# A change to a kernel

A Trainium2 kernel in raw Bass. Each change is traced through the code before it is run; then its result is given, and at the end why.

## The inputs

From the reference program:

~~~python
kernel_name = 'mk_macaron_d1_jaxref_r8_27e66d'
~~~

The reference program's inputs, by name, type and shape:

~~~text
L0_attn_x: float32 [8, 256, 256]
L0_attn_w_q: float32 [256, 256]
L0_attn_w_k: float32 [256, 256]
L0_attn_w_v: float32 [256, 256]
L0_attn_w_o: float32 [256, 256]
L0_attn_gate: float32 [1]
L0_attn_memories: float32 [4, 256, 256]
L0_attn_memory_norms: float32 [4, 256]
L0_ffn_w_gate: float32 [256, 64]
L0_ffn_w_shared_up: float32 [256, 128]
L0_ffn_w_shared_down: float32 [64, 256]
L0_ffn_w_up: float32 [64, 256, 64]
L0_ffn_w_down: float32 [64, 32, 256]
~~~

## The kernel

This version passes the check below. Parts that the changes do not touch are left out, as marked.

~~~python
from contextlib import ExitStack, contextmanager
import concourse.bass as bass
from concourse import mybir
F32 = mybir.dt.float32
BF16 = mybir.dt.bfloat16
U32 = mybir.dt.uint32
ALU = mybir.AluOpType
ACT = mybir.ActivationFunctionType
AX = mybir.AxisListType
P = 128
B, T, C = 8, 256, 256
N = B * T
NT = N // P
CC = C // P
E, H, HS = 64, 32, 64
# ... lines 16 to 25 stand in the diff
MEM = 4
CLIP = 1e-6
UNITS = 12
Q_SLOTS = (0, 0, 1, 1, 0, 2)
K_SLOTS = (0, 1, 0, 1, 2, 0)
STACK = HD * len(Q_SLOTS)
def need(eng, sem, count):
    if not (isinstance(count, int) and count <= 0):
        eng.wait_ge(sem, count)
class Own:
    def __init__(self, eng, sem):
        self.eng, self.sem, self.base, self.n = eng, sem, 0, 0
    def mark(self, ins):
        ins.then_inc(self.sem, 1)
        self.n += 1
    def settle(self):
        self.eng.wait_ge(self.sem, self.base + self.n)
    def link(self, ins):
        self.mark(ins)
        self.settle()
    @contextmanager
    def loop(self, start, end, per):
        total = self.base + self.n
        with self.eng.Fori(start, end) as i:
            self.base, self.n = i * per + (total - start * per), 0
# ... lines 51 to 57 stand in the diff
            return ctx.enter_context(nc.sbuf_tensor(name, shape, dt))
        def sem(name):
            return ctx.enter_context(nc.semaphore(name))
# ... lines 61 to 68 stand in the diff
        wsd = sb("wsd", [HS, C])
        wup = sb("wup", [P, CC, E, 2 * H])
        wdn = sb("wdn", [P, NG, C])
        X = sb("X", [P, NT, C])
        st = sb("st", [P, NT, 6])
        mean = sb("mean", [P, NT])
# ... lines 75 to 81 stand in the diff
        sh1 = sb("sh1", [P, HS])
        sh = sb("sh", [P, 2, HS])
        shT = sb("shT", [HS, 2, P])
        top8 = sb("top8", [P, 8])
# ... lines 86 to 98 stand in the diff
        hbig = [sb(f"hbig{u}", [P, EG * P]) for u in range(2)]
# ... lines 100 to 106 stand in the diff
        gt = sb("gt", [P, 4])
        mean_w = sb("mean_w", [P, P])
        causal = sb("causal", [P, 4, P], BF16)
        xn = sb("xn", [P, 2, C])
        xT2 = sb("xT2", [P, CC, T])
        qT = sb("qT", [P, CC * T])
        kT = sb("kT", [P, CC * T])
        rest = [sb(f"rest{w}", [P, CC * T]) for w in range(2)]
        part = [sb(f"part{w}", [P, 3, CC * T], BF16) for w in range(2)]
# ... lines 116 to 122 stand in the diff
        sigma = [sb(f"sigma{u}", [P, CC, T]) for u in range(2)]
        raw = sb("raw", [P, 2, MEM])
        rawc = sb("rawc", [P, 2, MEM])
        rel = sb("rel", [P, MEM])
# ... lines 127 to 129 left out
        memo = sb("memo", [P, 2, C])
        negmax = [sb(f"negmax{u}", [P, 4]) for u in range(2)]
        Pr = [sb(f"Pr{u}", [P, 512]) for u in range(2)]
        PT = [sb(f"PT{u}", [P, 512]) for u in range(2)]
        rl = sb("rl", [P, 2, NHEAD])
        mix = sb("mix", [P, 2, C])
        mixT = sb("mixT", [P, CC, T])
        x_loaded, w_loaded = sem("x_loaded"), sem("w_loaded")
        const_set, const_ready = sem("const_set"), sem("const_ready")
        dve_own = sem("dve_own")
# ... lines 140 to 153 stand in the diff
            sem("up_psum"), sem("eg_ready"), sem("h_ready"), sem("hT_psum"), sem("hT_ready"))
        y_psum, ya_ready, yb_ready = sem("y_psum"), sem("ya_ready"), sem("yb_ready")
        acc_set = [sem("acc_set0"), sem("acc_set1")]
        acc_done = [sem("acc_done0"), sem("acc_done1")]
        fin_loaded = [sem(f"fin_loaded{c}") for c in range(4)]
        summed, stored = sem("summed"), sem("stored")
        aw_loaded, gate_exp, gate_ready = sem("aw_loaded"), sem("gate_exp"), sem("gate_ready")
        xn2_ready, xT2_psum, xT2_ready = sem("xn2_ready"), sem("xT2_psum"), sem("xT2_ready")
        q_psum, q_ready, k_psum, k_ready, v_psum, v_ready = (
            sem("q_psum"), sem("q_ready"), sem("k_psum"), sem("k_ready"), sem("v_psum"), sem("v_ready"))
        expq_ready, sigma_ready = sem("expq_ready"), sem("sigma_ready")
        pool_own = sem("pool_own")
        thirds_ready, thirds_stored = sem("thirds_ready"), sem("thirds_stored")
        stacked = [sem("stacked0"), sem("stacked1")]
        raw_psum, raw_ready, rel_psum, rel_ready, wm_ready = (
            sem("raw_psum"), sem("raw_ready"), sem("rel_psum"), sem("rel_ready"), sem("wm_ready"))
        mem_psum, mem_used = sem("mem_psum"), sem("mem_used")
        s_psum, max_ready, p_ready, pt_psum, pt_ready, pv_done = (
            sem("s_psum"), sem("max_ready"), sem("p_ready"), sem("pt_psum"), sem("pt_ready"), sem("pv_done"))
        mix_ready, mixT_psum, mixT_ready, wo_psum, wo_used = (
            sem("mix_ready"), sem("mixT_psum"), sem("mixT_ready"), sem("wo_psum"), sem("wo_used"))
# ... lines 175 to 201 stand in the diff
                    for c in range(3):
# ... lines 203 to 229 stand in the diff
                    tiles = slice(4 * c, 4 * c + 4)
                    sp.dma_start(X[:, tiles, :], acc_t[0][:, tiles, :]).then_inc(fin_loaded[c], 16)
                    sp.dma_start(fin[:, tiles, :], acc_t[1][:, tiles, :]).then_inc(fin_loaded[c], 16)
            def stack(b, u):
                for w, (name, slots) in enumerate(((QS, Q_SLOTS), (KS, K_SLOTS))):
                    sp.wait_ge(thirds_ready, 2 * b + w + 1)
                    if u_first(b):
                        pass
                    else:
                        sp.wait_ge(stacked[u], (b - u) * (8 * 2 * len(Q_SLOTS)))
                    for k in range(3):
                        sp.dma_start(thirds[u, w, k].rearrange("(c p) t -> p c t", p=P),
                                     part[w][:, k, :].rearrange("p (c t) -> p c t", c=CC)).then_inc(thirds_stored, 16)
                    sp.wait_ge(thirds_stored, (2 * b + w + 1) * 48)
                    if not u_first(b):
                        sp.wait_ge(s_psum, (b - 1) * UNITS)
                    for s_, k in enumerate(slots):
                        sp.dma_start(name[u][HD * s_:HD * s_ + HD, :, :],
                                     thirds[u, w, k].rearrange("(h d) t -> d h t", d=HD)).then_inc(stacked[u], 16)
            def u_first(b):
                return isinstance(b, int) and b < 2
# ... lines 251 to 256 stand in the diff
                    attention_()
            for c in range(4):
                sp.wait_ge(summed, NT * (layers - 1) + 4 * c + 4)
                tiles = slice(4 * c, 4 * c + 4)
                sp.dma_start(out_t[:, tiles, :], X[:, tiles, :]).then_inc(stored, 16)
            sp.wait_ge(stored, 64)
# ... lines 263 to 269 stand in the diff
                g.memset(V[u][:], 1.0).then_inc(const_ready, 1)
# ... lines 271 to 281 stand in the diff
            pool.wait_ge(pool_own, 1)
            g.affine_select(out=causal[:], in_=causal[:], compare_op=ALU.is_ge, fill=-1e9, base=0,
                            pattern=[[0, 4], [-1, P]], channel_multiplier=1).then_inc(const_ready, 1)
# ... lines 285 to 319 stand in the diff
                    pool.wait_ge(thirds_stored, b * 96 - 48 + 48 * w)
                base = 1 + 8 * b + 4 * w
                g.tensor_copy(part[w][:, 0, :], src[:]).then_inc(pool_own, 1)
                pool.wait_ge(pool_own, base + 1)
                g.tensor_tensor(rest[w][:], src[:], part[w][:, 0, :], ALU.subtract).then_inc(pool_own, 1)
                pool.wait_ge(pool_own, base + 2)
                g.tensor_copy(part[w][:, 1, :], rest[w][:]).then_inc(pool_own, 1)
                pool.wait_ge(pool_own, base + 3)
                g.tensor_tensor(rest[w][:], rest[w][:], part[w][:, 1, :], ALU.subtract).then_inc(pool_own, 1)
                pool.wait_ge(pool_own, base + 4)
                g.tensor_copy(part[w][:, 2, :], rest[w][:]).then_inc(thirds_ready, 1)
            def attention_():
                pool.wait_ge(var_ready, 2)
                g.tensor_tensor(rstd[:], ve[:], minus_half[:], ALU.pow).then_inc(rstd_ready, 1)
# ... lines 334 to 336 left out
            for f in range(layers):
                moe(f)
                if attention and f == 0:
                    attention_()
        @block.scalar
        def _(act):
            a = nc.scalar
# ... lines 344 to 349 stand in the diff
                    s = 2 * i + u + NT * f
                    act.wait_ge(proj_ready, s + 1)
                    a.activation(en[:, u, :], bank[2 + u][:, HS:2 * HS + E], ACT.Exp, scale=-1.0).then_inc(e_ready, 1)
                def copy_shT(i, u):
                    s = 2 * i + u + NT * f
                    act.wait_ge(shT_psum, s + 1)
                    a.activation(shT[:, u, :], bank[5][0:HS, 0:P], ACT.Copy).then_inc(shT_ready, 1)
                def step(i, u, last=False):
# ... lines 358 to 363 left out
                with act.Fori(0, HALF - 1) as i:
                    step(i, 0)
                    step(i, 1)
# ... lines 367 to 372 stand in the diff
                    act.wait_ge(hT_psum, 2 * i + u + NG * f + 1)
                    a.activation(hT[u][:], bank[4][:], ACT.Copy).then_inc(hT_ready, 1)
                def exp_up(i, u):
                    act.wait_ge(up_psum, 2 * i + u + NG * f + 1)
                    v = bank[2 + u][:, 0:EG * 2 * H].rearrange("p (e h) -> p e h", e=EG)
                    a.activation(eg[u][:], v[:, :, 0:H], ACT.Exp, scale=-1.0).then_inc(eg_ready, 1)
                def copy_y(i, u):
                    act.wait_ge(y_psum, 2 * i + u + NG * f + 1)
                    if not (isinstance(i, int) and i == 0):
                        act.wait_ge(acc_done[0], i * 64 + (32 * u - 48 + ADDS * f))
                        act.wait_ge(acc_done[1], i * 64 + (32 * u - 48 + ADDS * f))
                    a.activation(ysb[u][:, 0:2, :], bank[5][:].rearrange("p (e c) -> p e c", e=2), ACT.Copy)\
                     .then_inc(ya_ready, 1)
# ... lines 386 to 411 left out
            def copy_qT(b, u):
# ... lines 413 to 415 left out
                a.activation(qT[:], bank[6][:], ACT.Copy).then_inc(q_ready, 1)
                act.wait_ge(q_ready, b + 1)
                a.activation(sigma[u][:].rearrange("p c t -> p (c t)"), qT[:], ACT.Exp).then_inc(expq_ready, 1)
            def copy_kT(b):
                act.wait_ge(k_psum, b + 1)
                need(act, thirds_ready, 2 * b)
                a.activation(kT[:], bank[6][:], ACT.Copy, scale=HD ** -0.5).then_inc(k_ready, 1)
            def copy_xT2(b):
                act.wait_ge(xT2_psum, b + 1)
                a.activation(xT2[:].rearrange("p c t -> p (c t)"), bank[7][:], ACT.Copy).then_inc(xT2_ready, 1)
# ... lines 426 to 429 left out
            def body(b, u, first=False, last=False):
                for n in range(UNITS):
# ... lines 432 to 439 left out
                    if n == 3 and not first:
                        act.wait_ge(mixT_psum, b)
                        a.activation(mixT[:].rearrange("p c t -> p (c t)"), bank[7][:], ACT.Copy).then_inc(mixT_ready, 1)
# ... lines 443 to 447 left out
            def attention_():
# ... lines 449 to 460 left out
                a.activation(mixT[:].rearrange("p c t -> p (c t)"), bank[7][:], ACT.Copy).then_inc(mixT_ready, 1)
            for f in range(layers):
                moe(f)
                if attention and f == 0:
                    attention_()
        @block.vector
        def _(dve):
            v = nc.vector
            own = Own(dve, dve_own)
            def stats(t):
                own.mark(v.bn_stats(st[:, t, :], X[:, t, :]))
            def variance():
                own.settle()
                own.mark(v.tensor_tensor(mean[:], st[:, :, 1], st[:, :, 4], ALU.add))
                own.mark(v.tensor_tensor(dev[:], st[:, :, 1], st[:, :, 4], ALU.subtract))
                own.link(v.tensor_tensor(ve[:], st[:, :, 2], st[:, :, 5], ALU.add))
                own.mark(v.tensor_scalar(mean[:], mean[:], 0.5, None, ALU.mult))
                own.mark(v.tensor_scalar(ve[:], ve[:], 1.0 / C, LN_EPS, ALU.mult, ALU.add))
                own.link(v.scalar_tensor_tensor(dev[:], dev[:], 0.25, dev[:], ALU.mult, ALU.mult))
# ... lines 480 to 499 stand in the diff
                    dve.wait_ge(e_ready, s + 1)
                    own.link(v.tensor_scalar_add(sg[:, u, 0:HS + E], en[:, u, :], 1.0))
                    own.link(v.reciprocal(sg[:, u, 0:HS + E], sg[:, u, 0:HS + E]))
                    own.mark(v.tensor_tensor(sh1[:], proj[:, HS:2 * HS], sg[:, u, 0:HS], ALU.mult))
                    own.link(v.max(top8[:], sg[:, u, HS:HS + E]))
                    v.tensor_tensor(sh[:, u, :], proj[:, 0:HS], sh1[:], ALU.mult).then_inc(sh_ready, 1)
                    own.mark(v.reduce_sum(ssum[:, 0:1], top8[:, 0:TOPK], AX.X))
                    own.link(v.memset(top8[:, TOPK:8], -1.0))
                    own.mark(v.reciprocal(ssum[:, 1:2], ssum[:, 0:1]))
                    own.link(v.match_replace(rep[:], top8[:], sg[:, u, HS:], -1.0))
# ... lines 510 to 570 stand in the diff
                def copy_y(i, u):
                    dve.wait_ge(y_psum, 2 * i + u + NG * f + 1)
                    if not (isinstance(i, int) and i == 0):
                        dve.wait_ge(acc_done[0], i * 64 + (32 * u - 32 + ADDS * f))
                        dve.wait_ge(acc_done[1], i * 64 + (32 * u - 32 + ADDS * f))
                    v.tensor_copy(ysb[u][:, 2:4, :], bank[6][:].rearrange("p (e c) -> p e c", e=2)).then_inc(yb_ready, 1)
# ... lines 577 to 585 left out
                with own.loop(1, NG // 2 - 1, 14) as i:
                    estep(i, 0)
                    estep(i, 1)
                estep(NG // 2 - 1, 0)
                estep(NG // 2 - 1, 1, last=True)
                for c in range(4):
                    dve.wait_ge(fin_loaded[c], 32 * (f + 1))
                    with own.loop(4 * c, 4 * c + 4, 1 if f + 1 < layers else 0) as t:
                        v.tensor_tensor(X[:, t, :], X[:, t, :], fin[:, t, :], ALU.add).then_inc(summed, 1)
                        if f + 1 < layers:
                            dve.wait_ge(summed, NT * f + t + 1)
# ... lines 597 to 614 left out
            def sigmas(b, u):
# ... lines 616 to 618 left out
                v.scalar_tensor_tensor(flat, qT[:], 0.0, flat, ALU.max, ALU.add).then_inc(sigma_ready, 1)
# ... lines 620 to 622 left out
            def rels(b):
                dve.wait_ge(rel_psum, b + 1)
                own.link(v.tensor_copy(rel[:], bank[6][:, 16:16 + MEM]))
                v.tensor_reduce(wsc[:, 0:1], rel[:], AX.X, ALU.max, negate=True).then_inc(rel_ready, 1)
# ... lines 627 to 651 left out
            def finalise(b):
# ... lines 653 to 664 left out
                v.tensor_tensor(mix[:], mix[:], memo[:], ALU.add).then_inc(mix_ready, 1)
            def residual(b):
                dve.wait_ge(wo_psum, b + 1)
                x2 = X[:, bass.ds(2 * b, 2), :]
                v.tensor_tensor(x2, x2, bank[7][:].rearrange("p (t c) -> p t c", t=2), ALU.add).then_inc(wo_used, 1)
# ... lines 670 to 694 left out
            def attention_():
                dve.wait_ge(gate_exp, 1)
                own.link(v.tensor_scalar_add(gt[:, 1:2], gt[:, 1:2], 1.0))
                own.link(v.reciprocal(gt[:, 2:3], gt[:, 1:2]))
                own.link(v.tensor_scalar(gt[:, 3:4], gt[:, 2:3], -1.0, 1.0, ALU.mult, ALU.add))
# ... lines 700 to 703 left out
                with own.loop(0, B // 2 - 1, 2 * 19) as i:
# ... lines 705 to 711 left out
            for f in range(layers):
                moe(f)
                if attention and f == 0:
                    attention_()
# ... lines 716 to 729 stand in the diff
                        last = m.matmul(bank[2 + u][:, 0:2 * HS + E], xT[:, u, P * c:P * c + P], wtok[:, c, :],
# ... lines 731 to 748 stand in the diff
                shared_down(0, 0)
                with pe.Fori(0, HALF - 1) as i:
                    project(i + 1, 0)
                    turn(i, 1)
                    shared_down(i, 1)
                    project(i + 1, 1)
                    turn(i + 1, 0)
# ... lines 756 to 766 stand in the diff
                        last.then_inc(sem_, 1)
                def up(i, u):
                    gi = 2 * i + u
                    pe.wait_ge(xd0_ready, gi + NG * f + 1)
                    pe.wait_ge(xd1_ready, gi + NG * f + 1)
                    for e in range(EG):
                        for c in range(CC):
                            last = m.matmul(bank[2 + u][:, 2 * H * e:2 * H * e + 2 * H], xdT[u][:, c, P * e:P * e + P],
                                            wup[:, c, EG * gi + e, :], start=(c == 0), stop=(c == CC - 1))
                    last.then_inc(up_psum, 1)
                def turn_hidden(i, u):
                    pe.wait_ge(h_ready, 2 * i + u + NG * f + 1)
                    for e in range(EG):
                        last = m.transpose(bank[4][:, P * e:P * e + P], hbig[u][:, P * e:P * e + P], ident[:])
                    last.then_inc(hT_psum, 1)
                def down(i, u):
                    gi = 2 * i + u
                    pe.wait_ge(hT_ready, gi + NG * f + 1)
                    if f or not isinstance(i, int) or i > 0 or u > 0:
                        pe.wait_ge(ya_ready, gi + NG * f)
                        pe.wait_ge(yb_ready, gi + NG * f)
                    for e in range(EG):
                        last = m.matmul(bank[5 + e // 2][:, C * (e % 2):C * (e % 2) + C], hT[u][:, P * e:P * e + P],
                                        wdn[:, gi, :], start=True, stop=True)
                    last.then_inc(y_psum, 1)
                def estep(i, u, last=False):
                    if not last:
                        turn_rows(i + u, 1 - u)
                    turn_hidden(i, u)
# ... lines 796 to 801 stand in the diff
                with pe.Fori(0, NG // 2 - 1) as i:
                    estep(i, 1)
                    estep(i + 1, 0)
                estep(NG // 2 - 1, 1, last=True)
            def scores(b, u, n):
# ... lines 807 to 813 left out
                for i, h in enumerate(heads):
                    m.matmul(out_[:, w * i:w * i + w], QS[u][:, h, q0:q0 + P], KS[u][:, h, 0:w],
                             start=(i == 0), stop=False, skip_group_check=True)
                diag = out_[:].rearrange("p (h t) -> p h t", t=w)[:, :, w - P:w]
                m.matmul(diag, identb[:], causal[:, 0:len(heads), :], start=False, stop=True,
# ... lines 819 to 906 left out
            def body(b, u, first=False, last=False):
                for n in range(UNITS):
# ... lines 909 to 924 left out
                    if n >= 2:
                        values(b, u, n - 2)
                    elif not first:
# ... lines 928 to 934 stand in the diff
                v_job(0)
                body(0, 0, first=True)
                with pe.Fori(0, B // 2 - 1) as i:
# ... lines 938 to 945 left out
            for f in range(layers):
                moe(f)
                if attention and f == 0:
                    attention_()
def kernel(L0_attn_x, L0_attn_w_q, L0_attn_w_k, L0_attn_w_v, L0_attn_w_o, L0_attn_gate, L0_attn_memories,
# ... lines 951 to 956 left out
    arrays = {
        "x": np.asarray(L0_attn_x).reshape(N, C),
        "w_tok": chunked(np.concatenate([np.asarray(L0_ffn_w_shared_up), np.asarray(L0_ffn_w_gate)], axis=1)),
        "w_shared_down": np.asarray(L0_ffn_w_shared_down),
        "w_up": np.asarray(L0_ffn_w_up).reshape(E, CC, P, 2 * H).transpose(2, 1, 0, 3),
        "w_down": np.asarray(L0_ffn_w_down).reshape(NG, P, C).transpose(1, 0, 2),
        "w_q": chunked(np.asarray(L0_attn_w_q).T),
        "w_k": chunked(np.asarray(L0_attn_w_k).T),
        "w_v": chunked(np.asarray(L0_attn_w_v).T),
        "w_o": chunked(np.asarray(L0_attn_w_o).T),
        "memories": chunked(np.asarray(L0_attn_memories).transpose(1, 0, 2).reshape(C, MEM * C)),
        "norms": chunked(np.asarray(L0_attn_memory_norms).T),
        "gate": np.asarray(L0_attn_gate).reshape(1, 1),
    }
    arrays = {k: np.ascontiguousarray(a) for k, a in arrays.items()}
# ... lines 972 to 980 stand in the diff
~~~

## The check

Each version is built for the chip and then run in the instruction-level simulator with its race detector on. The run must end, and the outputs must be finite and agree with the reference within bounds. A version can fail by a data race, a semaphore race, a deadlock, NaN or inf, wrong values, a read of memory that it has not written, or a refusal by the build. The simulator fills memory that was never written with NaN and refuses most reads of bytes that still belong to an earlier tile. The race detector takes semaphore waits and drains, with what follows from them, as order. Queue order serves between TensorE's matmuls and transposes, except in the row-tile case below; on another engine it does not order a compute instruction's write after an earlier compute instruction's read, whatever the distance. It also counts as data races, when nothing orders them, two engines on one PSUM bank and 32-partition quadrant, reads included; two matmuls from different row tiles of one tiling mode into one bank and quadrant; and two Pool instructions in which different Q7 cores both read or both write the same 16 partitions, the cores being counted from each operand's start partition. A wait on an engine's compute instruction covers its earlier compute instructions. Most reads of SBUF or PSUM bytes last written under another tensor's name are refused, padding included.

## Change 1, to the kernel above

~~~diff
--- before.py
+++ after.py
@@ -16,10 +16,12 @@
 TOPK, CAP = 6, 128
 EG = 4
 NG = E // EG
-ROW = C + E
+META = E + 1
+ROW = C + META
+SLOTS = E * CAP
+TABLE = SLOTS + TOPK * N
+DUMP = N + P
 HALF = NT // 2
-KEY0 = 2 * N
-DUMP = N + P
 LN_EPS = 1e-5
 NHEAD = 16
 HD = C // NHEAD
@@ -51,7 +53,7 @@
             yield i
             assert self.n == per, (self.n, per)
         self.base, self.n = total + (end - start) * per, 0
-def program(nc, x_in, w_tok, w_shared_down, w_up, w_down, w_q, w_k, w_v, w_o, memories, norms, gate, thirds, out, xn_rows, acc, layers=2, attention=True):
+def program(nc, x_in, w_tok, w_shared_down, w_up, w_down, w_q, w_k, w_v, w_o, memories, norms, gate, thirds, out, table, acc, layers=2, attention=True):
     ctx = ExitStack()
     with ctx:
         def sb(name, shape, dt=F32):
@@ -61,8 +63,11 @@
         bank = [ctx.enter_context(nc.psum_tensor(f"bank{i}", [P, 512], F32)) for i in range(8)]
         ident = sb("ident", [P, P])
         identb = sb("identb", [P, P], BF16)
-        keybase = sb("keybase", [P, HALF * P])
-        dump_row = sb("dump_row", [P, 1])
+        before = sb("before", [P, P], BF16)
+        ones = sb("ones", [P, P], BF16)
+        expert_no = sb("expert_no", [P, E])
+        slot_end = sb("slot_end", [P, E])
+        over_row = sb("over_row", [P, NT * TOPK])
         zrow = sb("zrow", [P, ROW])
         minus_half = sb("minus_half", [P, NT])
         wtok = sb("wtok", [P, CC, 2 * HS + E])
@@ -75,7 +80,7 @@
         dev = sb("dev", [P, NT])
         ve = sb("ve", [P, NT])
         rstd = sb("rstd", [P, NT])
-        xnw = sb("xnw", [P, 2, ROW])
+        rows = sb("rows", [P, NT, ROW])
         xT = sb("xT", [P, 2, CC * P])
         en = sb("en", [P, 2, HS + E])
         sg = sb("sg", [P, 2, HS + E + 2])
@@ -86,13 +91,16 @@
         rep = sb("rep", [P, E + 2])
         ssum = sb("ssum", [P, 3])
         mask = sb("mask", [P, 2, E], BF16)
-        K1 = sb("K1", [P, HALF * P])
-        L1 = sb("L1", [P, CAP])
-        K2 = sb("K2", [E, 2 * CAP])
-        L2 = sb("L2", [E, CAP])
-        ikey = sb("ikey", [P, E])
+        chosen = sb("chosen", [P, E], BF16)
+        end_of = sb("end_of", [P, 2, E])
+        fits = sb("fits", [P, E])
+        key = sb("key", [P, E])
+        key8 = sb("key8", [P, 8])
+        over = sb("over", [P, TOPK])
+        slot = sb("slot", [P, NT, TOPK], U32)
         IDX = sb("IDX", [P, E], U32)
         xg = [sb(f"xg{u}", [P, EG, ROW]) for u in range(2)]
+        meta = [sb(f"meta{u}", [P, EG, META]) for u in range(2)]
         xdT_both = sb("xdT", [P, 2, CC, EG * P])
         xdT = [xdT_both[:, u] for u in range(2)]
         eg = [sb(f"eg{u}", [P, EG, H]) for u in range(2)]
@@ -100,7 +108,7 @@
         hT = [sb(f"hT{u}", [P, EG * P]) for u in range(2)]
         ysb_both = sb("ysb", [P, 2, EG, C])
         ysb = [ysb_both[:, u] for u in range(2)]
-        fin = sb("fin", [P, NT, C])
+        fin = rows[:].rearrange("p t c -> p (t c)")[:, 0:NT * C].rearrange("p (t c) -> p t c", c=C)
         wq, wk, wv, wo = (sb(n, [P, CC, C]) for n in ("wq", "wk", "wv", "wo"))
         mems = sb("mems", [P, CC, MEM * C])
         nrm = sb("nrm", [P, CC, MEM])
@@ -116,7 +124,7 @@
         def stacks(ap, count):
             flat = ap.bitcast(BF16).rearrange("p (u h t) -> p u h t", u=count, h=NHEAD)
             return [flat[0:STACK, u] for u in range(count)]
-        QS = stacks(fin[:].rearrange("p t c -> p (t c)"), 2)
+        QS = stacks(rows[:].rearrange("p t c -> p (t c)")[:, 0:NT * C], 2)
         KS = stacks(ysb_both[:].rearrange("p u e c -> p (u e c)"), 1) + \
             stacks(xdT_both[:].rearrange("p u c s -> p (u c s)"), 1)
         V = [sb(f"V{u}", [P, 2, NHEAD, HD + 1]) for u in range(2)]
@@ -140,14 +148,13 @@
         var_ready, rstd_ready = sem("var_ready"), sem("rstd_ready")
         xn_ready, xT_psum, xT_ready, proj_ready, e_ready = (
             sem("xn_ready"), sem("xT_psum"), sem("xT_ready"), sem("proj_ready"), sem("e_ready"))
-        sh_ready, mask_ready, wrow_ready = sem("sh_ready"), sem("mask_ready"), sem("wrow_ready")
-        maskT_psum, keys_done, shT_psum, shT_ready = (
-            sem("maskT_psum"), sem("keys_done"), sem("shT_psum"), sem("shT_ready"))
+        sh_ready, mask_ready, weights_ready = sem("sh_ready"), sem("mask_ready"), sem("weights_ready")
+        empty_set, table_set, ids_set = sem("empty_set"), sem("table_set"), sem("ids_set")
+        chosen_ready, slot_psum, slot_ready, shT_psum, shT_ready = (
+            sem("chosen_ready"), sem("slot_psum"), sem("slot_ready"), sem("shT_psum"), sem("shT_ready"))
         shd_psum, x_shared = sem("shd_psum"), sem("x_shared")
-        row_stored = [sem("row_stored0"), sem("row_stored1")]
-        lists_ready, listsT_psum, idx_ready = (
-            sem("lists_ready"), sem("listsT_psum"), sem("idx_ready"))
-        gathered = [sem("gathered0"), sem("gathered1")]
+        row_ready, dispatched, meta_ready, idx_ready = sem("row_ready"), sem("dispatched"), sem("meta_ready"), sem("idx_ready")
+        slots_loaded = [sem("slots_loaded0"), sem("slots_loaded1")]
         t0_psum, t1_psum, xd0_ready, xd1_ready = (
             sem("t0_psum"), sem("t1_psum"), sem("xd0_ready"), sem("xd1_ready"))
         up_psum, eg_ready, h_ready, hT_psum, hT_ready = (
@@ -175,27 +182,25 @@
         ZPARTS = NT // 4 + 1
         INIT = [16 * NT, 16 * ZPARTS]
         ADDS = 16 * E // 2
-        def tile_of(i, u):
-            return i + HALF * u
         block = ctx.enter_context(nc.Block())
         @block.sync
         def _(sp):
             x_t = x_in.rearrange("(t p) c -> p t c", p=P)
             out_t = out.rearrange("(t p) c -> p t c", p=P)
-            rows_t = xn_rows[0:N, :].rearrange("(t p) c -> p t c", p=P)
+            slots_t = table[0:SLOTS, :].rearrange("(e p) c -> p e c", p=P)
+            empty = zrow[:].rearrange("p (o c) -> p o c", o=1)
             acc_t = [a[0:N, :].rearrange("(t p) c -> p t c", p=P) for a in acc]
             sp.dma_start(X[:], x_t).then_inc(x_loaded, 16)
             sp.dma_start(wtok[:], w_tok).then_inc(w_loaded, 16)
             sp.dma_start(wsd[:], w_shared_down).then_inc(w_loaded, 16)
+            sp.wait_ge(empty_set, 2)
+            for c in range(8):
+                sp.dma_start(slots_t[:, 8 * c:8 * c + 8, :], empty.to_broadcast([P, 8, ROW])).then_inc(table_set, 16)
             sp.dma_start(wup[:], w_up).then_inc(w_loaded, 16)
             sp.dma_start(wdn[:], w_down).then_inc(w_loaded, 16)
             for w, src in ((wq, w_q), (wk, w_k), (wv, w_v), (wo, w_o), (mems, memories), (nrm, norms)):
                 sp.dma_start(w[:], src).then_inc(aw_loaded, 16)
             sp.dma_start(gt[:, 0:1], gate.to_broadcast([P, 1])).then_inc(aw_loaded, 16)
-            sp.wait_ge(const_set, 1)
-            for u in range(2):
-                sp.dma_start(xn_rows[N + 64 * u:N + 64 * u + 64, :], zrow[64 * u:64 * u + 64, :])\
-                  .then_inc(row_stored[u], 16)
             def moe(f):
                 if f:
                     sp.wait_ge(fin_loaded[3], 32)
@@ -203,27 +208,23 @@
                         sp.wait_ge(fin_loaded[c], 32)
                 zeros = zrow[:, 0:C].rearrange("p (o c) -> p o c", o=1)
                 for c in range(ZPARTS):
-                    rows = acc[1][4 * P * c:min(4 * P * (c + 1), DUMP), :].rearrange("(t p) c -> p t c", p=P)
-                    sp.dma_start(rows, zeros.to_broadcast(list(rows.shape))).then_inc(acc_set[1], 16)
+                    part_ = acc[1][4 * P * c:min(4 * P * (c + 1), DUMP), :].rearrange("(t p) c -> p t c", p=P)
+                    sp.dma_start(part_, zeros.to_broadcast(list(part_.shape))).then_inc(acc_set[1], 16)
                 if not f:
                     sp.dma_start(acc[0][N:DUMP, :], zrow[:, 0:C]).then_inc(w_loaded, 16)
-                def store_rows(i, u):
-                    s = 2 * i + u + NT * f
-                    sp.wait_ge(wrow_ready, s + 1)
-                    sp.dma_start(rows_t[:, tile_of(i, u), :], xnw[:, u, :]).then_inc(row_stored[u], 16)
-                def store_x(i, u):
-                    s = 2 * i + u + NT * f
-                    sp.wait_ge(x_shared, s + 1)
-                    sp.dma_start(acc_t[0][:, tile_of(i, u), :], X[:, tile_of(i, u), :]).then_inc(acc_set[0], 16)
-                store_rows(0, 0)
-                with sp.Fori(0, HALF - 1) as i:
-                    store_rows(i, 1)
-                    store_x(i, 0)
-                    store_rows(i + 1, 0)
-                    store_x(i, 1)
-                store_rows(HALF - 1, 1)
-                store_x(HALF - 1, 0)
-                store_x(HALF - 1, 1)
+                with sp.Fori(0, NT) as t:
+                    sp.wait_ge(x_shared, t + NT * f + 1)
+                    sp.dma_start(acc_t[0][:, bass.ds(t, 1), :], X[:, bass.ds(t, 1), :]).then_inc(acc_set[0], 16)
+                def load_group(i, u):
+                    sp.dma_start(xg[u][:], slots_t[:, bass.ds(EG * (2 * i + u), EG), :]).then_inc(slots_loaded[u], 16)
+                sp.wait_ge(dispatched, 16 * TOPK * NT * (f + 1))
+                load_group(0, 0)
+                load_group(0, 1)
+                with sp.Fori(1, NG // 2) as i:
+                    for u in range(2):
+                        sp.wait_ge(t1_psum, 2 * i + (u - 1 + NG * f))
+                        sp.wait_ge(meta_ready, 2 * i + (u - 1 + NG * f))
+                        load_group(i, u)
                 for r in range(2):
                     sp.wait_ge(acc_done[r], ADDS * (f + 1))
                 for c in range(4):
@@ -251,6 +252,10 @@
             def attention_():
                 for b in range(B):
                     stack(b, b % 2)
+                    if b == 1:
+                        for c in range(8):
+                            sp.dma_start(slots_t[:, 8 * c:8 * c + 8, C:],
+                                         empty[:, :, C:].to_broadcast([P, 8, META])).then_inc(table_set, 16)
             for f in range(layers):
                 moe(f)
                 if attention and f == 0:
@@ -263,7 +268,9 @@
         @block.gpsimd
         def _(pool):
             g = nc.gpsimd
-            g.memset(zrow[:], 0.0).then_inc(const_set, 1)
+            g.memset(zrow[:, 0:ROW - 1], 0.0).then_inc(empty_set, 1)
+            g.iota(zrow[:, ROW - 1:ROW], [[0, 1]], base=N, channel_multiplier=1,
+                   allow_small_or_imprecise_dtypes=True).then_inc(empty_set, 1)
             g.memset(causal[:], 0.0).then_inc(pool_own, 1)
             g.memset(mean_w[:], 1.0 / T).then_inc(const_ready, 1)
             for u in range(2):
@@ -271,11 +278,16 @@
             for m in (ident, identb, hbig[0], hbig[1]):
                 g.memset(m[:], 0.0).then_inc(const_set, 1)
             g.memset(minus_half[:], -0.5).then_inc(const_set, 1)
-            g.iota(keybase[:], [[-1, HALF * P]], base=KEY0, channel_multiplier=0,
+            g.memset(before[:], 1.0).then_inc(const_set, 1)
+            g.memset(ones[:], 1.0).then_inc(const_set, 1)
+            for m, step, base in ((expert_no, 1, 0), (slot_end, CAP, CAP)):
+                g.iota(m[:], [[step, E]], base=base, channel_multiplier=0,
+                       allow_small_or_imprecise_dtypes=True).then_inc(const_set, 1)
+            g.iota(over_row[:], [[P, NT * TOPK]], base=SLOTS + 1, channel_multiplier=1,
                    allow_small_or_imprecise_dtypes=True).then_inc(const_set, 1)
-            g.iota(dump_row[:], [[0, 1]], base=N, channel_multiplier=1,
-                   allow_small_or_imprecise_dtypes=True).then_inc(const_set, 1)
-            pool.wait_ge(const_set, 8)
+            pool.wait_ge(const_set, 10)
+            g.affine_select(out=before[:], in_=before[:], compare_op=ALU.is_gt, fill=0.0, base=0,
+                            pattern=[[1, P]], channel_multiplier=-1).then_inc(const_ready, 1)
             for m in (ident, identb):
                 g.affine_select(out=m[:], in_=m[:], compare_op=ALU.not_equal, fill=1.0, base=0,
                                 pattern=[[-1, P]], channel_multiplier=1).then_inc(const_ready, 1)
@@ -285,35 +297,34 @@
             def moe(f):
                 pool.wait_ge(var_ready, 2 * f + 1)
                 g.tensor_tensor(rstd[:], ve[:], minus_half[:], ALU.pow).then_inc(rstd_ready, 1)
-                pool.wait_ge(idx_ready, f + 1)
-                for u in range(2):
-                    pool.wait_ge(row_stored[u], 16 * (1 + HALF * (f + 1)))
+                g.iota(rows[:, :, ROW - 1], [[P, NT]], base=0, channel_multiplier=1,
+                       allow_small_or_imprecise_dtypes=True).then_inc(ids_set, 1)
+                pool.wait_ge(ids_set, f + 1)
+                pool.wait_ge(table_set, 128 * (f + 1))
+                for t in range(NT):
+                    pool.wait_ge(row_ready, t + 1 + NT * f)
+                    pool.wait_ge(weights_ready, t + 1 + NT * f)
+                    pool.wait_ge(slot_ready, t + 1 + NT * f)
+                    for k in range(TOPK):
+                        g.indirect_dma_start(out=table[:, :],
+                                             out_offset=bass.IndirectOffsetOnAxis(slot[:, t, k:k + 1], 0),
+                                             in_=rows[:, t, :], in_offset=None).then_inc(dispatched, 16)
                 for r in range(2):
                     pool.wait_ge(acc_set[r], INIT[r] * (f + 1))
-                def gather(gi, e):
-                    g.indirect_dma_start(out=xg[gi % 2][:, e, :], out_offset=None, in_=xn_rows[:, :],
-                                         in_offset=bass.IndirectOffsetOnAxis(IDX[:, EG * gi + e:EG * gi + e + 1], 0))\
-                     .then_inc(gathered[gi % 2], 16)
-                def scatter(gi, e):
-                    r = e % 2
-                    if e == 0:
-                        pool.wait_ge(ya_ready, gi + NG * f + 1)
-                    if e == 2:
-                        pool.wait_ge(yb_ready, gi + NG * f + 1)
-                    if 2 * gi + e // 2 > 0:
-                        pool.wait_ge(acc_done[r], (2 * gi + e // 2) * 16 + ADDS * f)
-                    g.indirect_dma_start(out=acc[r][:, :],
-                                         out_offset=bass.IndirectOffsetOnAxis(IDX[:, EG * gi + e:EG * gi + e + 1], 0),
-                                         in_=ysb[gi % 2][:, e, :], in_offset=None, compute_op=ALU.add)\
-                     .then_inc(acc_done[r], 16)
-                for gi in range(NG + 2):
-                    if 2 <= gi < NG:
-                        pool.wait_ge(h_ready, gi - 1 + NG * f)
+                for gi in range(NG):
                     for e in range(EG):
-                        if gi < NG:
-                            gather(gi, e)
-                        if gi >= 2:
-                            scatter(gi - 2, e)
+                        r = e % 2
+                        if e == 0:
+                            pool.wait_ge(idx_ready, gi + NG * f + 1)
+                            pool.wait_ge(ya_ready, gi + NG * f + 1)
+                        if e == 2:
+                            pool.wait_ge(yb_ready, gi + NG * f + 1)
+                        if 2 * gi + e // 2 > 0:
+                            pool.wait_ge(acc_done[r], (2 * gi + e // 2) * 16 + ADDS * f)
+                        g.indirect_dma_start(out=acc[r][:, :],
+                                             out_offset=bass.IndirectOffsetOnAxis(IDX[:, EG * gi + e:EG * gi + e + 1], 0),
+                                             in_=ysb[gi % 2][:, e, :], in_offset=None, compute_op=ALU.add)\
+                         .then_inc(acc_done[r], 16)
             def thirds_of(src, ready, w, b):
                 pool.wait_ge(ready, b + 1)
                 if not (isinstance(b, int) and b == 0):
@@ -344,6 +355,9 @@
             def moe(f):
                 def copy_xT(i, u):
                     s = 2 * i + u + NT * f
+                    act.wait_ge(xn_ready, s + 1)
+                    a.activation(rows[:, bass.ds(2 * i + u, 1), 0:C].rearrange("p o c -> p (o c)"), xn[:, u, :], ACT.Copy)\
+                     .then_inc(row_ready, 1)
                     act.wait_ge(xT_psum, s + 1)
                     a.activation(xT[:, u, :], bank[u][:, 0:CC * P], ACT.Copy).then_inc(xT_ready, 1)
                 def exp_gates(i, u):
@@ -367,6 +381,10 @@
                 step(HALF - 1, 0)
                 step(HALF - 1, 1, last=True)
                 def copy_xd(i, u):
+                    act.wait_ge(slots_loaded[u], i * 16 + 16 * (NG // 2 * f + 1))
+                    if not (isinstance(i, int) and 2 * i + u < 2 and not f):
+                        act.wait_ge(h_ready, 2 * i + u + NG * f - 1)
+                    a.activation(meta[u][:], xg[u][:, :, C:ROW], ACT.Copy).then_inc(meta_ready, 1)
                     act.wait_ge(t0_psum, 2 * i + u + NG * f + 1)
                     a.activation(xdT[u][:, 0, :], bank[0][:], ACT.Copy).then_inc(xd0_ready, 1)
                 def copy_hT(i, u):
@@ -480,20 +498,21 @@
                 v.tensor_tensor(ve[:], ve[:], dev[:], ALU.add).then_inc(var_ready, 1)
             own.mark(v.memset(sg[:, 0, HS + E:], -1.0))
             own.mark(v.memset(sg[:, 1, HS + E:], -1.0))
-            dve.wait_ge(const_set, 8)
-            own.mark(v.tensor_scalar_add(keybase[E:P, :], keybase[E:P, :], -float(HALF * P)))
+            dve.wait_ge(const_set, 10)
             dve.wait_ge(x_loaded, 16)
             with own.loop(0, NT, 1) as t:
                 stats(t)
             variance()
             def moe(f):
                 dve.wait_ge(rstd_ready, 2 * f + 1 if attention else f + 1)
+                v.tensor_copy(chosen[:], expert_no[:]).then_inc(chosen_ready, 1)
                 def normalise(i, u):
-                    s = 2 * i + u + NT * f
-                    t = tile_of(i, u)
-                    dve.wait_ge(row_stored[u], 16 * (1 + HALF * f) + i * 16)
-                    v.tensor_scalar(xnw[:, u, 0:C], X[:, t, :], mean[:, bass.ds(t, 1)], rstd[:, bass.ds(t, 1)],
-                                    ALU.subtract, ALU.mult).then_inc(xn_ready, 1)
+                    t = 2 * i + u
+                    if f or not (isinstance(i, int) and i == 0):
+                        dve.wait_ge(xT_psum, t + NT * f - 1)
+                        dve.wait_ge(row_ready, t + NT * f - 1)
+                    v.tensor_scalar(xn[:, u, :], X[:, bass.ds(t, 1), :].rearrange("p o c -> p (o c)"), mean[:, bass.ds(t, 1)],
+                                    rstd[:, bass.ds(t, 1)], ALU.subtract, ALU.mult).then_inc(xn_ready, 1)
                 def route(i, u):
                     s = 2 * i + u + NT * f
                     proj = bank[2 + u]
@@ -510,61 +529,62 @@
                     v.tensor_tensor(mask[:, u, :], rep[:, 0:E], sg[:, u, HS:HS + E], ALU.is_lt).then_inc(mask_ready, 1)
                     own.link(v.tensor_scalar(ssum[:, 2:3], ssum[:, 1:2], 0.5, None, ALU.mult))
                     dve.wait_ge(mask_ready, s + 1)
-                    v.scalar_tensor_tensor(xnw[:, u, C:ROW], sg[:, u, HS:HS + E], ssum[:, 2:3], mask[:, u, :],
-                                           ALU.mult, ALU.mult).then_inc(wrow_ready, 1)
-                def collect(i, u):
-                    s = 2 * i + u + NT * f
-                    t = tile_of(i, u)
-                    q = slice(64 * u, 64 * u + 64)
-                    dve.wait_ge(maskT_psum, s + 1)
-                    v.tensor_tensor(K1[q, bass.ds(P * i, P)], bank[4][q, 0:P], keybase[q, bass.ds(P * i, P)], ALU.mult)\
-                     .then_inc(keys_done, 1)
-                    dve.wait_ge(shd_psum, s + 1)
-                    v.scalar_tensor_tensor(X[:, t, :], bank[6 + u][:, 0:C], 0.5, X[:, t, :], ALU.mult, ALU.add)\
+                    own.mark(v.tensor_tensor(end_of[:, u, :], slot_end[:], mask[:, u, :], ALU.mult))
+                    v.scalar_tensor_tensor(rows[:, bass.ds(2 * i + u, 1), C:C + E].rearrange("p o c -> p (o c)"),
+                                           sg[:, u, HS:HS + E], ssum[:, 2:3], mask[:, u, :],
+                                           ALU.mult, ALU.mult).then_inc(weights_ready, 1)
+                def place(i, u):
+                    t = 2 * i + u
+                    s = t + NT * f
+                    at = bank[4 + 3 * u][:, 0:E]
+                    dve.wait_ge(slot_psum, s + 1)
+                    own.link(v.tensor_tensor(fits[:], at, end_of[:, u, :], ALU.is_lt))
+                    own.link(v.scalar_tensor_tensor(key[:], at, 1.0, fits[:], ALU.add, ALU.mult))
+                    v.tensor_tensor(chosen[:], chosen[:], mask[:, u, :], ALU.add).then_inc(chosen_ready, 1)
+                    own.link(v.max(key8[:], key[:]))
+                    own.link(v.scalar_tensor_tensor(over[:], key8[:, 0:TOPK], 0.0, over_row[:, bass.ds(TOPK * t, TOPK)],
+                                                    ALU.is_equal, ALU.mult))
+                    v.scalar_tensor_tensor(slot[:, bass.ds(t, 1), :].rearrange("p o k -> p (o k)"), key8[:, 0:TOPK], -1.0,
+                                           over[:], ALU.add, ALU.add).then_inc(slot_ready, 1)
+                def add_shared(i, u):
+                    t = 2 * i + u
+                    x = X[:, bass.ds(t, 1), :].rearrange("p o c -> p (o c)")
+                    dve.wait_ge(shd_psum, t + NT * f + 1)
+                    v.scalar_tensor_tensor(x, bank[6][:, C * u:C * u + C], 0.5, x, ALU.mult, ALU.add)\
                      .then_inc(x_shared, 1)
                 normalise(0, 0)
                 normalise(0, 1)
                 route(0, 0)
-                with own.loop(0, HALF - 1, 18) as i:
+                with own.loop(0, HALF - 1, 28) as i:
                     normalise(i + 1, 0)
                     route(i, 1)
-                    collect(i, 0)
+                    place(i, 0)
+                    add_shared(i, 0)
                     normalise(i + 1, 1)
                     route(i + 1, 0)
-                    collect(i, 1)
+                    place(i, 1)
+                    add_shared(i, 1)
                 route(HALF - 1, 1)
-                collect(HALF - 1, 0)
-                collect(HALF - 1, 1)
-                dve.wait_ge(keys_done, NT * (f + 1))
-                def top_keys(lists, keys):
-                    for r in range(CAP // 8):
-                        own.link(v.max(lists[:, 8 * r:8 * r + 8], keys[:]))
-                        own.link(v.match_replace(keys[:], lists[:, 8 * r:8 * r + 8], keys[:], 0.0))
-                top_keys(L1, K1)
-                own.mark(v.tensor_copy(K2[:, 0:CAP], L1[0:E, :]))
-                own.link(v.tensor_copy(K2[:, CAP:], L1[E:P, :]))
-                top_keys(L2, K2)
-                v.tensor_copy(ssum[0:1, 0:1], L2[0:1, 0:1]).then_inc(lists_ready, 1)
-                dve.wait_ge(listsT_psum, f + 1)
-                own.link(v.tensor_scalar(ikey[:], bank[7][:, 256:256 + E], -1.0, float(KEY0), ALU.mult, ALU.add))
-                v.tensor_scalar(IDX[:], ikey[:], dump_row[:, 0:1], None, ALU.min).then_inc(idx_ready, 1)
+                place(HALF - 1, 0)
+                add_shared(HALF - 1, 0)
+                place(HALF - 1, 1)
+                add_shared(HALF - 1, 1)
                 def copy_xd(i, u):
                     dve.wait_ge(t1_psum, 2 * i + u + NG * f + 1)
                     v.tensor_copy(xdT[u][:, 1, :], bank[1][:]).then_inc(xd1_ready, 1)
                 def hidden(i, u):
                     gi = 2 * i + u
+                    dve.wait_ge(meta_ready, gi + NG * f + 1)
+                    v.tensor_copy(IDX[:, bass.ds(EG * gi, EG)], meta[u][:, :, META - 1]).then_inc(idx_ready, 1)
                     up = bank[2 + u][:, 0:EG * 2 * H].rearrange("p (e h) -> p e h", e=EG)
                     dve.wait_ge(eg_ready, gi + NG * f + 1)
                     own.link(v.tensor_scalar_add(eg[u][:], eg[u][:], 1.0))
                     own.link(v.reciprocal(eg[u][:], eg[u][:]))
                     own.link(v.tensor_tensor(eg[u][:], up[:, :, 0:H], eg[u][:], ALU.mult))
                     own.link(v.tensor_tensor(eg[u][:], up[:, :, H:], eg[u][:], ALU.mult))
-                    w = xg[u][:].rearrange("p e c -> p (e c)")[:, bass.ds(EG * gi + C, EG, ROW + 1)]
-                    w = w.rearrange("p (e o) -> p e o", o=1).to_broadcast([P, EG, H])
-                    diag = hbig[u][:].rearrange("p (e q) -> p e q", e=EG)
                     for e in range(EG):
                         last = v.tensor_scalar(hbig[u][:, e * P + e * H:e * P + e * H + H], eg[u][:, e, :],
-                                               xg[u][:, e, bass.ds(EG * gi + C + e, 1)], None, ALU.mult)
+                                               meta[u][:, e, bass.ds(EG * gi + e, 1)], None, ALU.mult)
                         if e < EG - 1:
                             own.mark(last)
                     last.then_inc(h_ready, 1)
@@ -716,14 +736,14 @@
         @block.tensor
         def _(pe):
             m = nc.tensor
-            pe.wait_ge(const_ready, 2)
-            pe.wait_ge(w_loaded, 80)
+            pe.wait_ge(const_ready, 7)
+            pe.wait_ge(w_loaded, 32)
             def moe(f):
                 def project(i, u):
                     s = 2 * i + u + NT * f
                     pe.wait_ge(xn_ready, s + 1)
                     for c in range(CC):
-                        last = m.transpose(bank[u][:, P * c:P * c + P], xnw[:, u, P * c:P * c + P], ident[:])
+                        last = m.transpose(bank[u][:, P * c:P * c + P], xn[:, u, P * c:P * c + P], ident[:])
                     last.then_inc(xT_psum, 1)
                     pe.wait_ge(xT_ready, s + 1)
                     for c in range(CC):
@@ -731,18 +751,19 @@
                                         start=(c == 0), stop=(c == CC - 1))
                     last.then_inc(proj_ready, 1)
                 def turn(i, u):
-                    s = 2 * i + u + NT * f
-                    q = slice(64 * u, 64 * u + 64)
+                    t = 2 * i + u
+                    s = t + NT * f
                     pe.wait_ge(sh_ready, s + 1)
                     pe.wait_ge(mask_ready, s + 1)
-                    if f or not isinstance(i, int) or i > 0 or u > 0:
-                        pe.wait_ge(keys_done, s)
-                    m.matmul(bank[4][q, 0:P], mask[:, u, :], identb[:], start=True, stop=True).then_inc(maskT_psum, 1)
+                    pe.wait_ge(chosen_ready, t + ((NT + 1) * f + 1))
+                    m.matmul(bank[4 + 3 * u][:, 0:E], ones[:], chosen[:], start=True, stop=False)
+                    m.matmul(bank[4 + 3 * u][:, 0:E], before[:], mask[:, u, :], start=False, stop=True)\
+                     .then_inc(slot_psum, 1)
                     m.transpose(bank[5][0:HS, 0:P], sh[:, u, :], ident[:]).then_inc(shT_psum, 1)
                 def shared_down(i, u):
                     s = 2 * i + u + NT * f
                     pe.wait_ge(shT_ready, s + 1)
-                    m.matmul(bank[6 + u][:, 0:C], shT[:, u, :], wsd[:], start=True, stop=True).then_inc(shd_psum, 1)
+                    m.matmul(bank[6][:, C * u:C * u + C], shT[:, u, :], wsd[:], start=True, stop=True).then_inc(shd_psum, 1)
                 project(0, 0)
                 project(0, 1)
                 turn(0, 0)
@@ -756,11 +777,9 @@
                     shared_down(i + 1, 0)
                 turn(HALF - 1, 1)
                 shared_down(HALF - 1, 1)
-                pe.wait_ge(lists_ready, f + 1)
-                m.transpose(bank[7][:, 256:256 + E], L2[:], ident[0:E, 0:E]).then_inc(listsT_psum, 1)
                 def turn_rows(i, u):
                     gi = 2 * i + u
-                    pe.wait_ge(gathered[u], 64 * (NG // 2 * f + 1) + i * 64)
+                    pe.wait_ge(slots_loaded[u], i * 16 + 16 * (NG // 2 * f + 1))
                     for c, sem_ in enumerate((t0_psum, t1_psum)):
                         for e in range(EG):
                             last = m.transpose(bank[c][:, P * e:P * e + P], xg[u][:, e, P * c:P * c + P], ident[:])
@@ -796,6 +815,7 @@
                     if not last:
                         up(i + u, 1 - u)
                     down(i, u)
+                pe.wait_ge(w_loaded, 80)
                 turn_rows(0, 0)
                 up(0, 0)
                 estep(0, 0)
@@ -928,7 +948,6 @@
                         values(b - 1, 1 - u, n + UNITS - 2)
             def attention_():
                 pe.wait_ge(aw_loaded, 112)
-                pe.wait_ge(const_ready, 6)
                 turn_x(0)
                 q_job(0)
                 k_job(0)
@@ -972,9 +991,9 @@
     nc = bacc.Bacc("TRN2", target_bir_lowering=False, num_devices=1)
     args = [nc.dram_tensor(k, a.shape, F32, kind="ExternalInput").ap() for k, a in arrays.items()]
     out = nc.dram_tensor("out", (N, C), F32, kind="ExternalOutput").ap()
-    xn_rows = nc.dram_tensor("xn_rows", (DUMP, ROW), F32, kind="Internal").ap()
+    table = nc.dram_tensor("table", (TABLE, ROW), F32, kind="Internal").ap()
     acc = [nc.dram_tensor(f"acc{r}", (DUMP, C), F32, kind="Internal").ap() for r in range(2)]
     thirds = nc.dram_tensor("thirds", (2, 2, 3, C, T), BF16, kind="Internal").ap()
-    program(nc, *args, thirds, out, xn_rows, acc)
+    program(nc, *args, thirds, out, table, acc)
     r = run_bass_kernel_spmd(nc, [arrays], core_ids=[0])
     return r.results[0]["out"].reshape(B, T, C)
~~~

### Trace

1. Hunks in order.
- Constants: ROW becomes 321; SLOTS = 8192; TABLE = 20480.
- `xn_rows` is replaced by the DRAM `table`. Among the new SBUF tensors are `before`, `ones`, `expert_no`, `slot_end`, `over_row`, `rows`, `chosen`, `slot` and `meta`. `fin` and `QS` become views of `rows`.
- Semaphores are replaced, among them `chosen_ready`, `slot_psum`, `dispatched`, `slots_loaded`, `meta_ready`.
- SP: table fill, a per-tile store of X, group loads, and a meta reset in attention.
- Pool: new constants, 96 scatters into `table` per layer, then the accumulating scatters.
- ACT: copies into `rows` and `meta`.
- DVE: `place` and `add_shared` replace `collect`.
- PE: the start waits become `const_ready` 7 and `w_loaded` 32; slot counts go to banks 4 and 7, and `shared_down` for both u goes to bank 6.

2. Constants. `const_set` counts four memsets, `minus_half`, `before`, `ones`, two iotas and `over_row`: 10, as waited. `const_ready` counts `mean_w`, two V, `before`, two identities and `causal`: 7. The counts agree.

3. Slot arithmetic. `chosen` starts as the expert number, so `ones` against it sums to 128e. `before` keeps 1 where column − partition > 0, a strict prefix over the tile. `at` is therefore 128e plus earlier picks, and `fits` compares it with 128(e+1) on chosen experts and 0 elsewhere. BF16 holds integers up to 63+16 exactly. A zero key gives −1 + SLOTS + 1 + 128j + p; the largest, j = 95 and p = 127, is 20479, inside 20480 rows. Tiles run in token order, so the first 128 tokens per expert are kept.

4. Does `chosen` race? `turn` at t = 0 waits 1 (the initial copy), at t = 1 waits 2, at t = 15 waits 16; layer 1 starts at 18, after 17 increments. `place` overwrites `chosen` only after `slot_psum`, whose increment follows both matmuls. Ordered. Bank 4 at tile 2 is rewritten after `chosen_ready` 3, which follows both reads of tile 0, so that holds too.

5. `xn` reuse. `normalise` at t = 2 waits for `xT_psum` and `row_ready` of 1, both tile 0's; at t = 15 it waits for 14. In layer 1, t = 0 waits 15, and `rstd_ready` already follows the attention work. `rows` is rewritten by `fin` only after SP waited `dispatched` 1536 = 16·6·16, so the scatters have finished reading.

6. Table initialisation. SP waits `empty_set` 2 before copying `zrow`, and Pool waits `table_set` 128, then 256. The second batch follows SP's wait for all of layer 0's scatters, hence all group loads. All loaded columns are written. Group loads wait for `t1_psum` and `meta_ready` of 2i+u−1, which free `xg[u]`; `meta` is rewritten after `h_ready` of two groups earlier, and the `IDX` copy precedes that on DVE. Closed.

7. `pe.wait_ge(w_loaded, 32)`: which loads meet it? `wtok` and `wsd` give 32, but SP issues `wup` and `wdn` on the same semaphore with no wait for the first two; only `empty_set` stands between. The Trainium skill's DMA page states that completion is not FIFO per issuing engine and that in-flight DMAs sharing a semaphore can fill each other's count. Increments of `wup` could therefore meet this 32 while `wsd` is unfinished. The old wait for 80 took the total. This is a semaphore race by the rules; whether it is reported ahead of other faults depends on when the late increments arrive, behind eight table fills of about 1.3 MB.

8. Bank 6. The writer is `m.matmul(bank[6][:, C * u:C * u + C], shT[:, u, :], wsd[:], ...)`, and the reader is `bank[6][:, C * u:C * u + C]` in `add_shared`. Formerly the pair used banks 6 and 7. What orders `shared_down(i, 1)` against `add_shared(i, 0)`?

9. At i = 0, layer 0, DVE runs `normalise(1,0)`, `route(0,1)`, `place(0,0)`, `add_shared(0,0)`. PE, after `shared_down(0,0)`, runs `project(1,0)`, `turn(0,1)`, `shared_down(0,1)`. `turn(0,1)` waits `sh_ready` 2 and `mask_ready` 2 from `route(0,1)`, and `chosen_ready` 2 from inside `place(0,0)`. All precede `add_shared(0,0)` on DVE. `shared_down(0,1)` adds only `shT_ready` 2, and `copy_shT` waits only for `shT_psum`. PE has no wait on `x_shared`.

10. Could the left-out ACT `step` supply the order? A later `copy_xT(1,1)` would wait for `normalise(1,1)`, which follows `add_shared(0,0)`, but it also needs `project(1,1)`, issued on PE after `shared_down(0,1)`. Placed before `copy_shT(0,1)` it would form a cycle. In the other direction, `add_shared(0,0)` waits `shd_psum` 1, which says nothing about the second matmul. The two are unordered.

11. A middle trip repeats it: `turn(i+1, 0)` waits for the `chosen` update of `place(i, 1)`, while `add_shared(i, 1)` reads bank 6 after it and `shared_down(i+1, 0)` writes that bank. At the end, `shared_down(7,1)` waits for `chosen_ready` from `place(7,0)`, again before `add_shared(7,0)`. Columns differ, but the Trainium skill's PSUM page says disjoint columns of one bank and quadrant still collide, and the check counts it as a data race.

12. Forecast. Two faults stand: the partial `w_loaded` wait and the shared bank 6. The bank pair is unordered on every trip and is reached in the first routing tiles, likely before the late weight increments land; a data race is expected first, with the semaphore race as the main alternative.

Verdict before the run: it fails with a data race (chance of passing: 4 in 100).

### Result

The version failed with a semaphore race.

~~~text
SemaphoreRace: PE (I-4638) waits for semaphore $101 w_loaded >= 32, which can be met by SP (I-53) (incremented it to 16), SP (I-54) (incremented it to 32) and also by SP (I-64) (incremented it to 48), SP (I-65) (incremented it to 64): on hardware the wait may pass after either.
~~~

## Trying a fix

Step 7 found it: PE's wait for 32 counts SP I-53 and I-54, `wtok` and `wsd`; I-64 and I-65, `wup` and `wdn`, can fill it. Those loads must follow the first two. Steps 8 to 11's bank 6 pair is mended too, with a wait on `x_shared`.

~~~diff
--- before.py
+++ after.py
@@ -197,4 +197,5 @@
             for c in range(8):
                 sp.dma_start(slots_t[:, 8 * c:8 * c + 8, :], empty.to_broadcast([P, 8, ROW])).then_inc(table_set, 16)
+            sp.wait_ge(w_loaded, 32)
             sp.dma_start(wup[:], w_up).then_inc(w_loaded, 16)
             sp.dma_start(wdn[:], w_down).then_inc(w_loaded, 16)
@@ -764,4 +765,5 @@
                     s = 2 * i + u + NT * f
                     pe.wait_ge(shT_ready, s + 1)
+                    need(pe, x_shared, s)
                     m.matmul(bank[6][:, C * u:C * u + C], shT[:, u, :], wsd[:], start=True, stop=True).then_inc(shd_psum, 1)
                 project(0, 0)
~~~

SP now starts `wup` only after both early loads have landed, so no later increment can meet 32, and 80 stays the total. `shared_down` for tile s waits for s additions; the addition of tile s - 1 needs only PE work issued earlier, so no cycle appears in the printed order. The remaining risk is a fault in the 96 indirect scatters into `table` or in left-out lines that the first message hid. Chance of passing: 77 in 100.

The patched version passed the check.

It was not run on a chip. The SP wait cures the race; no run tested the `x_shared` wait alone. "Those loads must follow the first two" is too strong: a semaphore of their own for the first two, `wtok` and `wsd`, would also do. SP's later DMAs now start behind `wtok` and `wsd`. PE's `shared_down` gives up overlap with the previous tile's `add_shared`; separate banks would keep it, with bank 7's slot counts moved.

## Why change 1 failed

The deciding rule is in the message and in the Trainium skill's DMA page: engines finish independently, and DMAs in flight on one semaphore can fill each other's count. Before the change PE waited for 80, the total of all five DMAs on `w_loaded`, which no subset can meet. A run on a chip could use weights that have not all landed, depending on timing; none was made.

The trace in hindsight. Step 12 went wrong. Step 7 had the real cause, but step 12 ranked it second because the bank pair was "reached in the first routing tiles, likely before the late weight increments land". Step 7's last sentence had already let the report depend on "when the late increments arrive". The rule concerns which increments can meet the wait, not which do in one run, so the fault was certain. `pe.wait_ge(w_loaded, 32)` also stands ahead of every matmul on PE, so it precedes any access to bank 6.

The second fault, steps 8 to 11, follows from the printed waits: `shared_down(0, 1)` has no order against `add_shared(0, 0)`. No run reported it. The patched version orders the pair with the wait on `x_shared`, and its pass does not show that the pair would have been reported without it.

To carry over. When a change lowers a DMA semaphore wait from the total to a partial count, check whether later DMAs on that semaphore can be issued before the earlier ones have landed. If they can, the race is certain whatever the expected arrival times.
